# A change to a kernel

A Trainium2 kernel in raw Bass. Each change is traced through the code before it is run; then its result is given, and at the end why.

## The inputs

From the reference program:

~~~python
kernel_name = 'mk_decoder_preln_d1_seqx_r4_0c82c5'
~~~

The reference program's inputs, by name, type and shape:

~~~text
x: float32 [16, 128, 256]
ctx_1024: float32 [16, 128, 256]
mask_1x1xSxS2_bk0: bool [1, 1, 128, 128]
L0_attn_W_Q: float32 [16, 64, 256]
L0_attn_b_Q: float32 [16, 64]
L0_attn_W_K: float32 [16, 64, 256]
L0_attn_b_K: float32 [16, 64]
L0_attn_W_V: float32 [16, 64, 256]
L0_attn_b_V: float32 [16, 64]
L0_attn_W_O: float32 [16, 256, 64]
L0_attn_b_O: float32 [256]
L0_xattn_Wq: float32 [256, 256]
L0_xattn_bq: float32 [256]
L0_xattn_Wk: float32 [256, 256]
L0_xattn_bk: float32 [256]
L0_xattn_Wv: float32 [256, 256]
L0_xattn_bv: float32 [256]
L0_xattn_Wo: float32 [256, 256]
L0_xattn_bo: float32 [256]
L0_ffn_gate_w: float32 [8, 256]
L0_ffn_gate_b: float32 [8]
L0_ffn_rms_w: float32 [8]
L0_ffn_w1: float32 [8, 256, 512]
L0_ffn_b1: float32 [8, 512]
L0_ffn_w2: float32 [8, 512, 256]
L0_ffn_b2: float32 [8, 256]
~~~

## The kernel

This version passes the check below. Parts that the changes do not touch are left out, as marked.

~~~python
from collections import namedtuple
from contextlib import ExitStack
import concourse.bass as bass
from concourse import mybir
F32 = mybir.dt.float32
F32R = mybir.dt.float32r
U8 = mybir.dt.uint8
ALU = mybir.AluOpType
ACT = mybir.ActivationFunctionType
AX = mybir.AxisListType
P = 128
D = 256
KD = D // P
GROUPS = 4
TILES = 4
GT = TILES * P
QUADS = 16
PERIOD = QUADS
HEADS = 16
DH1, DH2 = 64, 16
CHUNKS1 = HEADS * DH1 // P
EXPERTS, HID = 8, 512
MCH = EXPERTS * HID // P
PIECE = 512
N1, N2 = 16, 4
LN_EPS = 1e-5
F32_EPS = 1.1920928955078125e-07
MASKED = -2.0 ** 60
# ... lines 29 to 31 left out
NBIAS = BK2 + 2
Count = namedtuple("Count", "credit per")
def nth(count, ph, g, i):
    return count.credit + GROUPS * sum(count.per[:ph]) + g * count.per[ph] + i + 1
SLOT = Count(0, (16, 16, 0))
SLOT_F1 = Count(1, (16, 16, 0))
OUT = Count(0, (16, 8, 0))
OUT_F1 = Count(1, (16, 8, 0))
PART = Count(0, (16, 0, 0))
SPLIT = Count(0, (16, 2, 0))
SPLIT_F2 = Count(2, (16, 2, 0))
SLOT_F2 = Count(2, (16, 16, 0))
SLOT_F4 = Count(4, (16, 16, 0))
QK = Count(0, (16, 4, 0))
QK_F1 = Count(1, (16, 4, 0))
VJ = Count(0, (16, 2, 0))
VJ_F1 = Count(1, (16, 2, 0))
OPROJ = Count(2, (8, 2, 0))
GRP = Count(0, (1, 1, 1))
GRP_F1 = Count(1, (1, 1, 1))
CTX = Count(0, (0, 1, 0))
MSTEP = Count(0, (0, 0, MCH))
MSTEP_F2 = Count(2, (0, 0, MCH))
MSTEP_F4 = Count(4, (0, 0, MCH))
XTE = Count(0, (KD, KD, KD))
LNST = Count(0, (TILES, TILES, TILES))
KQ_IN = 9 * 16
STAGED = 2 * 16
def build(nc, x, ctxT, mask, pieces, gateT, biases, rows, out):
    with ExitStack() as ctx:
        def sb(name, shape, dt):
            return ctx.enter_context(nc.sbuf_tensor(name, shape, dt))
        def bank(name):
            return ctx.enter_context(nc.psum_tensor(name, [P, 512], F32))
        def sem(name):
            return ctx.enter_context(nc.semaphore(name))
        arena = sb("arena", [P, MCH * 2 * PIECE], F32R)
        work = (N1 + N2) * 2 * PIECE
        def piece(i, lo, k, a, b):
            at = i * 2 * PIECE + lo * PIECE + k * 256
            return arena[:, at + a:at + b]
        def region(cols):
            nonlocal work
            at = work
            work += cols
            return arena[:, at:at + cols]
        V = region(4096).rearrange("p (r t h s c) -> p r t h s c", r=2, t=TILES, h=4, s=2)
        K = region(4096).rearrange("p (r s b h c) -> p r s b h c", r=2, s=2, b=TILES, h=2)
        Q = region(2048).rearrange("p (r s c) -> p r s c", r=2, s=2)
        AT = region(2048).rearrange("p (r s c) -> p r s c", r=2, s=2)
        assert work == MCH * 2 * PIECE
        V2 = [arena[:, at:at + 4096].rearrange("p (s t u c) -> p s t u c", s=2, t=TILES, u=8)
              for at in (0, (N1 + N2) * 2 * PIECE)]
        KEYS = (N1 + N2) * 2 * PIECE + 4096
        KP = arena[:, KEYS:KEYS + 2048].rearrange("p (r s c) -> p r s c", r=2, s=2)
        KS = arena[0:96, 4096:12288].rearrange("p (r u h t) -> p r u h t", r=2, u=4, h=2)
        QS = arena[0:96, 12288:16384].rearrange("p (r u t) -> p r u t", r=2, u=4)
        PT = sb("PT", [P, 2, 2, 512], F32R)
        XT = sb("XT", [P, 2, KD, GT], F32R)
        CT = [sb("CT", [P, 2, KD, GT], F32R)[:, :, :, :],
              arena[:, KEYS + 2048:KEYS + 4096].rearrange("p (s k t) -> p s k t", s=2, k=KD)]
        gate = sb("gate", [P, KD, 2, EXPERTS], F32R)
        probs = sb("probs", [P, 4, 512], F32)
        xs = sb("xs", [P, GROUPS * TILES, D], F32)
        xn = sb("xn", [P, TILES, D], F32)
# ... lines 97 to 110 left out
        rinv = sb("rinv", [P, 4, 4], F32)
        st = sb("st", [P, TILES, 6], F32)
        mv = sb("mv", [P, TILES, 2], F32)
        ve = sb("ve", [P, TILES], F32)
        rstd = sb("rstd", [P, TILES], F32)
        lg = sb("lg", [P, 5, TILES * EXPERTS], F32)
        gs = sb("gs", [P, 8, TILES], F32)
        oraw = sb("oraw", [P, 2, 512], F32)
        opart = sb("opart", [P, 512], F32)
        b2raw = sb("b2raw", [EXPERTS, D], F32)
        b2half = sb("b2half", [EXPERTS, 2, D], F32R)
        ones = sb("ones", [EXPERTS, P], F32R)
        stage = nc.dram_tensor("stage", (2, 2, 2, P, GT), F32, kind="Internal").ap()
        A0, A1, S0, S1, T, O, Y0, Y1 = (bank(n) for n in ("A0", "A1", "S0", "S1", "T", "O", "Y0", "Y1"))
        S, Y = (S0, S1), (Y0, Y1)
        H = (S0, S1, A0, A1)
        x_in = [sem("x_in0"), sem("x_in")]
        b_in = sem("b_in")
        b2_in = sem("b2_in")
        b2_split = sem("b2_split")
        b2_ps = sem("b2_ps")
        b2_sum = sem("b2_sum")
        ready_b = sem("ready_b")
        c_in = sem("c_in")
        w_in = [sem(f"w_in{i}") for i in range(4)]
        out_dma = sem("out_dma")
        ready = sem("ready")
        ready_v = sem("ready_v")
        w_hi = sem("w_hi")
        w_split = sem("w_split")
        e_hi = sem("e_hi")
        e_split = sem("e_split")
        scores_ps = sem("scores_ps")
        maxed = sem("maxed")
        exped = sem("exped")
        inverted = sem("inverted")
        normed = sem("normed")
        pt_ps = sem("pt_ps")
        pt_hi = sem("pt_hi")
        pt_lo = sem("pt_lo")
        pv_ps = sem("pv_ps")
        o_part = sem("o_part")
        o_sum = sem("o_sum")
# ... lines 154 to 176 left out
        act_done = sem("act_done")
        h_hi = sem("h_hi")
        h_lo = sem("h_lo")
        f2_ps = sem("f2_ps")
        lg_ps = sem("lg_ps")
# ... lines 182 to 195 left out
        LGV = 12
        XT_AT = 3
        SCORES = (7, 11)
        BOTH = (0, 1)
        QK1 = ({5: (0, BOTH), 6: (1, BOTH), 7: (2, BOTH), 8: (3, BOTH)},
               {0: (0, (0,)), 1: (0, (1,)), 4: (1, (0,)), 5: (1, (1,)),
                6: (2, (0,)), 7: (2, (1,)), 8: (3, (0,)), 11: (3, (1,))})
        V1 = ({9: (0, BOTH), 10: (1, BOTH)},
              {12: (0, (0,)), 13: (0, (1,)), 14: (1, (0,)), 15: (1, (1,))})
        XT1 = ((3, 4), (2, 3))
        ALL = tuple(range(TILES))
        STATS1 = ({0: ALL}, {-6: ALL[:2], -5: ALL[2:]})
        AGGR1 = (0, -4)
        NORM1 = ({1: ALL}, {-1: ALL[:2], 0: ALL[2:]})
        RESIDUAL1 = (QUADS + 6, QUADS + 1)
        CROSS = ((0, 1), (0, 0), (1, 0), (1, 1))
        def opening(g):
            return isinstance(g, int) and g == 0
        def steps(name, ph, g, v, lag=0):
            v -= lag
            if name == "quad":
                q = v - SCORES[ph]
                return [(q,)] if 0 <= q < QUADS else []
            if name in ("qk", "v"):
                if ph == 0:
                    j = v - XT_AT - 1
                    return [(j, BOTH)] if 0 <= j < 16 else []
                jobs = (QK1 if name == "qk" else V1)[g > 0]
                return [jobs[v]] if v in jobs else []
            if name in ("qk_out", "v_out", "qk_last", "v_last"):
                own = name.endswith("last")
                done = [j for j, halves in steps(name.split("_")[0], ph, g, v if own else v - 1)
                        if 1 in halves]
                return [(j,) for j in done if own == (ph == 0 and j == 15)]
            if name == "proj":
                q = v - SCORES[ph]
                if ph == 0:
                    return [(q // 2, (2 * (q % 2), 2 * (q % 2) + 1))] if 0 <= q < QUADS else []
                return {8: [(0, (0, 1))], 9: [(0, (2, 3))], 16: [(1, (0, 1))],
                        17: [(1, (2, 3))]}.get(q, [])
            if name in ("residual", "bias"):
                at = QUADS - 1 if ph == 0 else RESIDUAL1[g == GROUPS - 1]
                if name == "residual":
                    return [()] if v - SCORES[ph] == at else []
                part = v - SCORES[ph] - at - ((2, 0)[g == GROUPS - 1] if ph == 1 else 1)
                return [(part,)] if 0 <= part < 2 else []
            ahead = ph == 2 or ph == 1 and g > 0
            if name in ("stats", "norm"):
                tiles = (STATS1 if name == "stats" else NORM1)[ahead]
                return [(tiles[v],)] if v in tiles else []
            if name == "aggr":
                return [()] if v == AGGR1[ahead] else []
            if name in ("xt0", "xt1"):
                k = int(name[2])
                return [()] if v == (XT1[g > 0][k] if ph == 1 else XT_AT + k) else []
            if name in ("xt0_out", "xt1_out"):
                return steps(name[:3], ph, g, v - (ph == 1 and g > 0))
            if name == "ctx":
                return [(g + 1, v - 11)] if ph == 1 and g + 1 < GROUPS and 11 <= v < 15 else []
            raise ValueError(name)
        def run(order, does, ph, g, earlier, slots=PERIOD, later=()):
            for n in range(slots):
                for name, what, lags in order[earlier[0][0] if earlier and n < TURN else min(ph, 1)]:
                    for p, gg, v in [(*e, n + (i + 1) * PERIOD) for i, e in reversed([*enumerate(earlier)])] \
                            + [(ph, g, n)] + [(*e, n - PERIOD) for e in later]:
                        if p < 2 or name in ("stats", "aggr", "norm", "xt0", "xt1"):
                            for args in steps(what, p, gg, v, lags[min(p, 1)]):
                                does[name](p, gg, *args)
                if name_extra := does.get("slot"):
                    name_extra(ph, g, n)
        def attentions(eng, order, does):
            run(order, does, 0, 0, ())
            with eng.Fori(1, GROUPS) as g:
                run(order, does, 0, g, ((0, g - 1),))
            run(order, does, 1, 0, ((0, GROUPS - 1),), later=((1, 1),))
            for g in range(1, GROUPS):
                run(order, does, 1, g, ((1, g - 1), (1, g - 2))[:g],
                    later=((1, g + 1) if g + 1 < GROUPS else (2, 0),))
            run(order, does, 2, 0, ((1, GROUPS - 1), (1, GROUPS - 2)), DRAIN)
        DRAIN = 20
        TURN = 8
        LEAD = 4
        def v2(g, lo, job):
            return V2[g % 2][:, lo, 2 * job:2 * job + 2, :, :].rearrange(
                "p t u (h c) -> p (t u) h c", h=4)[:, :, 0:4:3, :]
        def bank1(g, i):
            return (A0, A1)[(i + (g == 0)) % 2]
        def v2_raw(g, job):
            return bank1(g, 4 + job)[:, :].rearrange("p (u h c) -> p u h c", h=2, c=DH2)
        def w_order(i):
            return [j for n in range(PERIOD) for j in weight_slots(n)].index(i) + 1
        def w_piece(j):
            return [i for n in range(PERIOD) for i in weight_slots(n)][j]
        def weight_slots(n):
            return {2: (0, 1, 2), 3: (3,), 4: (4,), 5: (5, 6), 6: (7, 8), 7: (9, 10),
                    8: (11, 12), 9: (13,), 10: (14,), 11: (15,), 12: (16,), 13: (17,), 14: (18,),
                    15: (19,)}.get(n, ())
        PE_ORDER = (
            (("scores", "quad", (0, 0)), ("xt1", "xt1", (0, 0)), ("proj", "proj", (4, 6)),
             ("pv", "quad", (2, 5)), ("transpose", "quad", (1, 3)), ("v", "v", (0, 0)),
             ("qk", "qk", (0, 0)), ("xt0", "xt0", (0, 0))),
            (("pv", "quad", (2, 5)), ("scores", "quad", (0, 0)), ("proj", "proj", (4, 6)),
             ("xt1", "xt1", (0, 0)), ("v", "v", (0, 0)), ("qk", "qk", (0, 0)),
             ("xt0", "xt0", (0, 0)), ("transpose", "quad", (1, 3))))
        ACT_ORDER = (
            (("probs", "quad", (2, 4)), ("xt1", "xt1_out", (0, 0)), ("v", "v_out", (0, 0)),
             ("qk", "qk_out", (0, 0)), ("exp", "quad", (0, 1)), ("out", "quad", (2, 5)),
             ("v", "v_last", (0, 0)), ("qk", "qk_last", (0, 0)), ("xt0", "xt0_out", (0, 0))),
            (("probs", "quad", (2, 4)), ("exp", "quad", (0, 1)), ("out", "quad", (2, 5)),
             ("xt1", "xt1_out", (0, 0)), ("v", "v_out", (0, 0)), ("qk", "qk_out", (0, 0)),
             ("xt0", "xt0_out", (0, 0))))
        DVE_ORDER = (
            (("inverse", "quad", (1, 2)), ("out", "quad", (3, 5)), ("probs", "quad", (2, 4)),
             ("xt1", "xt1_out", (0, 0)), ("max", "quad", (0, 0)), ("residual", "residual", (4, 6)),
             ("v", "v_out", (0, 0)), ("qk", "qk_out", (0, 0)), ("stats", "stats", (0, 0)),
             ("aggr", "aggr", (0, 0)), ("norm", "norm", (0, 0)), ("v", "v_last", (0, 0)),
             ("qk", "qk_last", (0, 0)), ("xt0", "xt0_out", (0, 0))),
            (("inverse", "quad", (1, 2)), ("probs", "quad", (2, 4)), ("out", "quad", (3, 5)),
             ("max", "quad", (0, 0)), ("xt1", "xt1_out", (0, 0)), ("v", "v_out", (0, 0)),
             ("qk", "qk_out", (0, 0)), ("xt0", "xt0_out", (0, 0)), ("stats", "stats", (0, 0)),
             ("aggr", "aggr", (0, 0)), ("norm", "norm", (0, 0)), ("residual", "residual", (4, 6))))
        POOL_ORDER = (
# ... lines 318 to 325 left out
        def _(sp):
            def tokens(g):
                sp.dma_start(xs[:, TILES * g:TILES * (g + 1), :], x[g]).then_inc(x_in[g > 0], 16)
            def context(g):
                sp.dma_start(craw[:, :].rearrange("p (k t) -> p k t", k=KD),
                             ctxT[g]).then_inc(c_in, 16)
# ... lines 332 to 334 left out
            for j in range(4, N1 + N2):
# ... lines 336 to 339 left out
                if j == 10:
                    context(0)
            def experts(g):
                for j in range(4):
                    if isinstance(g, int):
                        sp.wait_ge(w_split, N1 + N2 - 3 + j)
                    else:
                        sp.wait_ge(e_split, g * 4 + j - 3)
                    sp.dma_start(wst[:, j, :], pieces[N1 + N2 + g * 4 + j]).then_inc(w_in[j], 16)
            def stack_free(g, r):
                if opening(g):
                    sp.wait_ge(k_zero, 2 * r + 2)
                    if r:
                        sp.wait_ge(oproj, nth(OPROJ, 0, GROUPS - 1, CHUNKS1 - 1))
                    else:
                        sp.wait_ge(qk_ps, nth(QK, 0, GROUPS - 1, 15))
                else:
                    sp.wait_ge(scores_ps, nth(SLOT, 1, g, 8 * r + 7 - QUADS))
            def stack_keys(g, r):
                sp.wait_ge(qk_lo, nth(QK_F1, 1, g, CROSS.index((r, 1))))
                if g > 0:
                    sp.wait_ge(kq_in[r], KQ_IN * g)
# ... lines 362 to 370 left out
            def stack_queries(g, r):
                sp.wait_ge(qk_lo, nth(QK_F1, 1, g, CROSS.index((r, 0))))
                if g > 0:
                    sp.wait_ge(kq_in[r], KQ_IN * g)
                for s in range(2):
                    sp.dma_start(stage[r, 1, s], Q[:, r, s, :].bitcast(F32)).then_inc(q_staged, 16)
                stack_free(g, r)
                sp.wait_ge(q_staged, STAGED * (2 * g + r + 1))
                for i, s in enumerate((0, 0, 1)):
                    sp.dma_start(QS[32 * i:32 * i + 32, r, :, :].bitcast(F32),
                                 stage[r, 1, s].rearrange("(u d) t -> d u t", d=32)).then_inc(kq_in[r], 16)
# ... lines 382 to 395 left out
        def _(pe):
            def three(acc, lhs, rhs, first=True, last=True, shared=False):
                for i, (a, b) in enumerate(((0, 0), (0, 1), (1, 0))):
                    mm = pe.matmul(acc, lhs[a], rhs[b], start=first and i == 0,
                                   stop=last and i == 2, skip_group_check=shared)
                return mm
            def bank_free(g, i):
                if g > 0 and i == 0:
                    pe.wait_ge(v_lo, nth(VJ_F1, 1, g - 1, g == 1))
                elif i < 2 or (g > 0 and i == 2):
                    pe.wait_ge(xt_lo, nth(XTE, 1, g, i - (g > 0)))
                else:
                    pe.wait_ge(qk_lo, nth(QK_F1, 1, g, i - 2))
            def project_qk(ph, g, job, halves):
                if ph == 0:
                    c, is_k = job // 2, (job + 1) % 2
# ... lines 412 to 428 left out
                if 1 in halves:
                    mm.then_inc(qk_ps, 1)
            def project_v(ph, g, job, halves):
                if ph == 0:
                    pe.wait_ge(v_lo, nth(VJ_F1, ph, g, job - 1))
# ... lines 434 to 450 left out
                if 1 in halves:
                    mm.then_inc(v_ps, 1)
            def scores(ph, g, n):
                c = n // 2
                if ph == 0 and n % 2 == 0:
# ... lines 456 to 458 left out
                if ph == 1 and n == 0 and opening(g):
                    pe.wait_ge(ready_v, 2)
                pe.wait_ge(exped, nth(SLOT_F2, ph, g, n - 2))
                if ph == 1:
                    pe.sem_inc(pe_gate, 1)
# ... lines 464 to 466 left out
                for j in range(2):
# ... lines 468 to 473 left out
                    else:
                        r, u = c // 4, c % 4
                        mm = pe.matmul(acc.rearrange("p (h c) -> p h c", h=2), QS[:, r, u, at],
                                       KS[:, r, u, :, at], start=False, stop=True, skip_group_check=True)
                mm.then_inc(scores_ps, 1)
            def transpose_probs(ph, g, n):
                pe.wait_ge(normed, nth(SLOT, ph, g, n))
                pe.wait_ge(pt_lo, nth(SLOT_F1, ph, g, n - 1))
                for u in range(4):
                    mm = pe.transpose(T[:, u * P:(u + 1) * P], probs[:, n % 4, u * P:(u + 1) * P],
                                      ident[:, :])
                mm.then_inc(pt_ps, 1)
            def probs_v(ph, g, n):
                c = n // 2
                pe.wait_ge(pt_lo, nth(SLOT_F1, ph, g, n))
                if ph == 0 or n % 2 == 0:
                    pe.wait_ge(o_sum, nth(OUT_F1, ph, g, (n if ph == 0 else n // 2) - 1))
# ... lines 491 to 503 left out
                else:
                    if n < 2:
                        pe.wait_ge(v_lo, nth(VJ_F1, ph, g, n))
                    for u in range(4):
                        b, h = 2 * (n % 2) + u // 2, u % 2
                        mm = three(O[0:32, b * P:(b + 1) * P],
                                   [V2[g % 2][:, s, b, c, 32 * h:32 * h + 32] for s in (0, 1)],
                                   [PT[:, n % 2, s, u * P:(u + 1) * P] for s in (0, 1)],
                                   h == 0, h == 1)
                mm.then_inc(pv_ps, 1)
            def project_out(ph, g, c, tiles):
                chunks = CHUNKS1 if ph == 0 else 2
                if ph == 0:
# ... lines 517 to 533 left out
            def transpose_tokens(ph, g, banks, free, halves=range(KD)):
                pe.wait_ge(ln_x, nth(GRP, ph, g, 0))
                for k in halves:
                    if free[k]:
                        pe.wait_ge(*free[k])
                    for t in range(TILES):
                        mm = pe.transpose(banks[k][:, t * P:(t + 1) * P], xn[:, t, k * P:(k + 1) * P],
                                          ident[:, :])
                    mm.then_inc(xt_ps, 1)
            def transpose_group(ph, g, k):
                if ph == 0 and opening(g):
                    free = (None, None)
                elif ph == 1 and g > 0:
                    free = ((v_lo, nth(VJ_F1, 1, g - 1, g > 1)), (qk_lo, nth(QK_F1, 1, g, 0)))
                else:
                    free = ((v_lo, nth(VJ_F1, ph, g, -1)), (qk_lo, nth(QK_F1, ph, g, -1)))
                transpose_tokens(ph, g, (A1, A0), free, (k,))
            pe.wait_ge(ready, 2)
            pe.wait_ge(b2_split, 3)
            for i in range(2):
                mm = pe.matmul(Y0[:, 0:D], ones[:, :], b2half[:, i, :], start=i == 0, stop=i == 1)
            mm.then_inc(b2_ps, 1)
            attentions(pe, PE_ORDER, {
                "scores": scores, "transpose": transpose_probs, "pv": probs_v, "proj": project_out,
                "qk": project_qk, "v": project_v,
                "xt0": lambda ph, g: transpose_group(ph, g, 0),
                "xt1": lambda ph, g: transpose_group(ph, g, 1)})
            def up(g, m):
                pe.wait_ge(act_done, nth(MSTEP_F4, 2, g, m - 4))
                if m == 0:
                    pe.wait_ge(xt_lo, nth(XTE, 2, g, KD - 1))
                pe.wait_ge(e_split, m + 1)
                for k in range(KD):
                    mm = three(H[m % 4][:, :], [arena[:, m * 2 * PIECE + s * PIECE + k * P:
                                                      m * 2 * PIECE + s * PIECE + (k + 1) * P]
                                                for s in (0, 1)],
                               [XT[:, s, k, :] for s in (0, 1)], k == 0, k == KD - 1)
                mm.then_inc(f1_ps, 1)
            def down(g, m):
                pe.wait_ge(h_lo, nth(MSTEP_F4, 2, g, m))
                if m == 0:
                    pe.wait_ge(y_read, nth(GRP_F1, 2, g, -1))
                for t in range(TILES):
                    mm = three(Y[t // 2][:, (t % 2) * D:(t % 2 + 1) * D],
                               [PT[:, m % 2, s, t * P:(t + 1) * P] for s in (0, 1)],
                               [piece(m, s, 1, 0, D) for s in (0, 1)],
                               m == 0 and t % 2 == 0, m == MCH - 1, True)
                mm.then_inc(f2_ps, 1)
            def logits(g):
                pe.wait_ge(xt_lo, nth(XTE, 2, g, KD - 1))
                for t in range(TILES):
                    for i, (k, s) in enumerate(((0, 0), (0, 1), (1, 0), (1, 1))):
                        mm = pe.matmul(T[:, t * 2 * EXPERTS:(t + 1) * 2 * EXPERTS],
                                       XT[:, s, k, t * P:(t + 1) * P],
                                       gate[:, k, :, :].rearrange("p s e -> p (s e)"),
                                       start=i == 0, stop=i == 3)
                mm.then_inc(lg_ps, 1)
            def experts(g):
                last = isinstance(g, int) and g == GROUPS - 1
                for m in range(MCH + 2):
                    if m == MCH - 1 and not last:
                        transpose_tokens(2, g + 1, (T, O), ((lg_v, g * LGV + 1), None))
                    if m < MCH:
                        up(g, m)
                    if m == 1:
                        logits(g)
                    if m >= 2:
                        down(g, m - 2)
            with pe.Fori(0, GROUPS - 1) as g:
                experts(g)
            experts(GROUPS - 1)
        @block.scalar
        def _(act):
            act.dma_start(bias[:, :], biases).then_inc(b_in, 16)
            act.dma_start(rowc[:, :], rows[0:1, 0:2 * D + 2 * EXPERTS].to_broadcast(
                [P, 2 * D + 2 * EXPERTS])).then_inc(b_in, 16)
            at = 2 * D + 2 * EXPERTS
            act.dma_start(b2raw[:, :], rows[0:1, at:at + EXPERTS * D].rearrange("o (e d) -> (o e) d", e=EXPERTS)
                          ).then_inc(b2_in, 16)
            act.dma_start(msk[:, :], mask).then_inc(b_in, 16)
            act.dma_start(gst[:, :], gateT).then_inc(b_in, 16)
            def tokens_hi(ph, g, banks, halves=range(KD)):
                for k in halves:
                    act.wait_ge(xt_ps, nth(XTE, ph, g, k))
                    act.activation(XT[:, 0, k, :], banks[k][:, :], ACT.Copy).then_inc(xt_hi, 1)
            def weight_hi(i):
                j = w_order(i) - 1
                act.wait_ge(w_in[j % 4], 16 * (j // 4 + 1))
                scale = (DH1 ** -0.5 if i < N1 and i % 4 == 0 else DH2 ** -0.5 if i == N1 else 1.0)
                act.activation(arena[:, i * 2 * PIECE:i * 2 * PIECE + PIECE], wst[:, j % 4, :], ACT.Copy,
                               scale=scale).then_inc(w_hi, 1)
            def qk_evac(ph, g, job):
                if ph == 0:
                    c, is_k, bank = job // 2, (job + 1) % 2, A0
                else:
                    (c, is_k), bank = CROSS[job], bank1(g, job)
# ... lines 630 to 634 left out
                act.wait_ge(qk_ps, nth(QK, ph, g, job))
                if not is_k:
                    col = (BQ1 if ph == 0 else BQ2) + c
                    last = act.activation(Q[:, c % 2, 0, :], bank[:, :], ACT.Identity,
# ... lines 639 to 649 left out
            def v_evac(ph, g, job):
                act.wait_ge(v_ps, nth(VJ, ph, g, job))
                if ph == 0:
                    cp, t = job // 4, job % 4
                    if t == 0 and (cp > 1 or not opening(g)):
                        act.wait_ge(pv_ps, nth(SLOT_F2, ph, g, 4 * (cp - 1) - 1))
                    act.activation(V[:, cp % 2, t, :, 0, :], A1[:, 0:256].rearrange("p (h c) -> p h c", h=4),
                                   ACT.Copy).then_inc(v_hi, 1)
                else:
                    if g < 2:
                        act.wait_ge(v_zero, 4 + 2 * g)
                    else:
                        act.wait_ge(pv_ps, nth(SLOT_F2, ph, g - 2, QUADS - 1))
                    act.activation(v2(g, 0, job), v2_raw(g, job), ACT.Copy).then_inc(v_hi, 1)
            def xt_evac(ph, g, k):
                tokens_hi(ph, g, (A1, A0), (k,))
            def exp_probs(ph, g, n):
                act.wait_ge(maxed, nth(SLOT, ph, g, n))
                act.wait_ge(pt_ps, nth(SLOT_F4, ph, g, n - 4))
                for u in range(4):
                    last = act.activation(probs[:, n % 4, u * P:(u + 1) * P],
                                          S[n % 2][:, u * P:(u + 1) * P], ACT.Exp,
                                          bias=nm[:, n % 4, u:u + 1], accum_out=rsum[:, n % 4, u:u + 1])
                last.then_inc(exped, 1)
            def probs_hi(ph, g, n):
                act.wait_ge(pt_ps, nth(SLOT_F4, ph, g, n))
                act.wait_ge(pv_ps, nth(SLOT_F2, ph, g, n - 2))
                act.activation(PT[:, n % 2, 0, :], T[:, :], ACT.Copy).then_inc(pt_hi, 1)
            def out_first(ph, g, n):
                c = n // 2
                if ph == 0:
                    act.wait_ge(pv_ps, nth(SLOT_F2, ph, g, n))
                    act.activation(opart[DH1:P, :], O[DH1:P, :], ACT.Copy).then_inc(o_part, 1)
                elif n % 4 == 3:
                    r, at = c // 4, 32 * (c % 4)
                    act.wait_ge(pv_ps, nth(SLOT_F2, ph, g, n))
                    act.wait_ge(o_lo, nth(SPLIT_F2, ph, g, r - 2))
                    act.activation(oraw[at:at + 32, r, :], O[0:32, :], ACT.Identity,
                                   bias=bias[0:32, BV2 + c:BV2 + c + 1]).then_inc(o_sum, 1)
            def expert_hi(m):
                at = m * 2 * PIECE
                act.wait_ge(w_in[m % 4], 16 * ((N1 + N2 + m) // 4 + 1))
                act.activation(arena[:, at:at + PIECE], wst[:, m % 4, :], ACT.Copy).then_inc(e_hi, 1)
            def weights(ph, g, n):
                if ph == 2 and DRAIN - LEAD <= n < DRAIN:
                    if n == DRAIN - LEAD:
                        act.wait_ge(pv_ps, nth(SLOT_F2, 1, GROUPS - 1, QUADS - 1))
                    expert_hi(n - DRAIN + LEAD)
                if ph == 0 and isinstance(g, int):
                    for i in weight_slots(n):
                        weight_hi(i)
                    if n == 3:
                        act.wait_ge(b2_ps, 1)
                        act.activation(b2sum[:, :], Y0[:, 0:D], ACT.Copy).then_inc(b2_sum, 1)
                    if n == 15:
                        act.activation(gate[:, :, 0, :], gst[:, :].rearrange("p (k e) -> p k e", k=KD),
                                       ACT.Copy).then_inc(w_hi, 1)
            attentions(act, ACT_ORDER, {
                "exp": exp_probs, "probs": probs_hi, "out": out_first, "qk": qk_evac, "v": v_evac,
                "xt0": lambda ph, g: xt_evac(ph, g, 0), "xt1": lambda ph, g: xt_evac(ph, g, 1),
                "slot": weights})
            def experts(g):
                last = isinstance(g, int) and g == GROUPS - 1
                for m in range(MCH):
                    act.wait_ge(f1_ps, nth(MSTEP, 2, g, m))
                    act.wait_ge(h_lo, nth(MSTEP_F4, 2, g, m - 4))
                    act.activation(probs[:, m % 4, :], H[m % 4][:, :], ACT.Gelu,
                                   bias=bias[:, B1 + m:B1 + m + 1]).then_inc(act_done, 1)
                    act.wait_ge(act_done, nth(MSTEP_F4, 2, g, m))
                    act.wait_ge(f2_ps, nth(MSTEP_F2, 2, g, m - 2))
                    act.activation(PT[:, m % 2, 0, :], probs[:, m % 4, :], ACT.Copy).then_inc(h_hi, 1)
                    if isinstance(g, int) and g == 0 and m + LEAD < MCH:
                        expert_hi(m + LEAD)
                    if m == 12:
                        act.wait_ge(lg_v, g * LGV + 8)
                        act.activation(lg[:, 4, :], lg[:, 3, :], ACT.Exp, scale=2.0).then_inc(lg_exp, 1)
                if not last:
                    tokens_hi(2, g + 1, (T, O))
            experts(0)
            with act.Fori(1, GROUPS - 1) as g:
                experts(g)
            experts(GROUPS - 1)
        @block.vector
        def _(dve):
            def sub_lo(out_, src, hi, sem_):
                dve.tensor_tensor(out_, src, hi.bitcast(F32), ALU.subtract).then_inc(sem_, 1)
            def ln_stats(ph, g, t):
                tile_ = (g * TILES + t)
                dve.bn_stats(st[:, t, :], xs[:, tile_, :] if isinstance(tile_, int) else
                             xs[:, bass.ds(tile_, 1), :].rearrange("p a d -> p (a d)")
                             ).then_inc(ln_stat, 1)
            def ln_finish(ph, g):
                dve.wait_ge(ln_stat, nth(LNST, ph, g, TILES - 1))
                dve.sem_inc(dve_gate, 1)
                for t in range(TILES):
                    last = dve.bn_aggr(mv[:, t, :], st[:, t, :])
                last.then_inc(ln_aggr, 1)
                dve.wait_ge(ln_aggr, nth(GRP, ph, g, 0))
                dve.tensor_scalar(ve[:, :], mv[:, :, 1], LN_EPS, None, ALU.add).then_inc(ln_var, 1)
            def ln_apply(ph, g, tiles):
                dve.wait_ge(ln_rstd, nth(GRP, ph, g, 0))
                if not (ph == 0 and isinstance(g, int) and g == 0):
                    dve.wait_ge(xt_ps, nth(XTE, ph, g, -1))
                for t in tiles:
                    tile_ = g * TILES + t
                    src = xs[:, tile_, :] if isinstance(tile_, int) else \
                        xs[:, bass.ds(tile_, 1), :].rearrange("p a d -> p (a d)")
                    last = dve.tensor_scalar(xn[:, t, :], src, mv[:, t, 0:1], rstd[:, t:t + 1],
                                             ALU.subtract, ALU.mult)
                if tiles[-1] == TILES - 1:
                    last.then_inc(ln_x, 1)
            def tokens_lo(ph, g, banks, halves=range(KD)):
                for k in halves:
                    dve.wait_ge(xt_hi, nth(XTE, ph, g, k))
                    last = dve.tensor_tensor(XT[:, 1, k, :], banks[k][:, :], XT[:, 0, k, :].bitcast(F32),
                                             ALU.subtract)
                    last.then_inc(xt_lo, 1)
            def weight_lo(i):
                dve.wait_ge(w_hi, w_order(i))
                scale = (DH1 ** -0.5 if i < N1 and i % 4 == 0 else DH2 ** -0.5 if i == N1 else 1.0)
                at = i * 2 * PIECE
                dve.scalar_tensor_tensor(arena[:, at + PIECE:at + 2 * PIECE],
                                         wst[:, (w_order(i) - 1) % 4, :], scale,
                                         arena[:, at:at + PIECE].bitcast(F32), ALU.mult,
                                         ALU.subtract).then_inc(w_split, 1)
# ... lines 775 to 796 left out
            def v_low(ph, g, job):
                dve.wait_ge(v_hi, nth(VJ, ph, g, job))
                if ph == 0:
                    r, t = job // 4 % 2, job % 4
                    sub_lo(V[:, r, t, :, 1, :], A1[:, 0:256].rearrange("p (h c) -> p h c", h=4),
                           V[:, r, t, :, 0, :], v_lo)
                else:
                    sub_lo(v2(g, 1, job), v2_raw(g, job), v2(g, 0, job), v_lo)
            def constants():
                dve.wait_ge(b_in, 64)
                dve.wait_ge(ready, 2)
                dve.tensor_scalar(dropped[:, :], msk[:, :], 0.0, MASKED, ALU.is_equal, ALU.mult)
                dve.tensor_copy(identr[:, :], ident[:, :]).then_inc(ready_v, 1)
            dve.memset(mhalf[:, :], -0.5).then_inc(ready_v, 1)
            def row_max(ph, g, n):
                dve.wait_ge(scores_ps, nth(SLOT, ph, g, n))
                s3 = S[n % 2][:, :].rearrange("p (u c) -> p u c", u=4)
                dve.tensor_reduce(nm[:, n % 4, :], s3, axis=AX.X, op=ALU.max, negate=True
                                  ).then_inc(maxed, 1)
            def row_inverse(ph, g, n):
                dve.wait_ge(exped, nth(SLOT_F2, ph, g, n))
                dve.reciprocal(rinv[:, n % 4, :], rsum[:, n % 4, :]).then_inc(inverted, 1)
            def probs_low(ph, g, n):
                dve.wait_ge(pt_hi, nth(SLOT, ph, g, n))
                sub_lo(PT[:, n % 2, 1, :], T[:, :], PT[:, n % 2, 0, :], pt_lo)
            def out_sum(ph, g, n):
                c = n // 2
# ... lines 824 to 834 left out
                elif n % 4 == 1:
                    r, at = c // 4, 32 * (c % 4)
                    dve.wait_ge(pv_ps, nth(SLOT_F2, ph, g, n))
                    dve.wait_ge(o_lo, nth(SPLIT_F2, ph, g, r - 2))
                    dve.tensor_scalar(oraw[at:at + 32, r, :], O[0:32, :], bias[0:32, BV2 + c:BV2 + c + 1],
                                      None, ALU.add).then_inc(o_sum, 1)
            def add_residual(ph, g):
                dve.wait_ge(oproj, nth(OPROJ, ph, g, OPROJ.per[ph] - 1))
                for j in range(2):
                    at = g * TILES + 2 * j
                    dst = xs[:, bass.ds(at, 2), :] if not isinstance(at, int) else xs[:, at:at + 2, :]
                    last = dve.tensor_tensor(dst, Y[j][:, :].rearrange("p (t d) -> p t d", t=2), dst,
                                             ALU.add)
                last.then_inc(y_read, 1)
            def stats(ph, g, tiles):
                if ph == 0:
                    dve.wait_ge(x_in[not (isinstance(g, int) and g == 0)],
                                16 if isinstance(g, int) and g == 0 else (GROUPS - 1) * 16)
                else:
                    dve.wait_ge(x_ready, nth(GRP, ph - 1, g, 0))
                    dve.sem_inc(dve_gate, 1)
                for t in tiles:
                    ln_stats(ph, g, t)
            def xt_low(ph, g, k):
                tokens_lo(ph, g, (A1, A0), (k,))
            def expert_lo(m):
                at = m * 2 * PIECE
                dve.wait_ge(e_hi, m + 1)
                sub_lo(arena[:, at + PIECE:at + 2 * PIECE], wst[:, m % 4, :], arena[:, at:at + PIECE],
                       e_split)
            def weights(ph, g, n):
                if ph == 2 and DRAIN - LEAD <= n < DRAIN:
                    expert_lo(n - DRAIN + LEAD)
                if ph == 0 and isinstance(g, int):
                    late = weight_slots(n) if n < 8 else weight_slots(n - 1) if n > 8 else ()
                    for i in late + (weight_slots(n) if n == PERIOD - 1 else ()):
                        weight_lo(i)
                    if g == 0 and n == 12:
                        constants()
                    if n == 15:
                        dve.wait_ge(w_hi, N1 + N2 + 1)
                        sub_lo(gate[:, :, 1, :], gst[:, :].rearrange("p (k e) -> p k e", k=KD),
                               gate[:, :, 0, :], w_split)
            attentions(dve, DVE_ORDER, {
                "max": row_max, "inverse": row_inverse, "probs": probs_low, "out": out_sum,
                "qk": qk_low, "v": v_low, "residual": add_residual, "stats": stats,
                "aggr": ln_finish, "norm": ln_apply, "xt0": lambda ph, g: xt_low(ph, g, 0),
                "xt1": lambda ph, g: xt_low(ph, g, 1), "slot": weights})
            def gating(g, step):
                def after(n):
                    dve.wait_ge(lg_v, g * LGV + n)
                def l3(i):
                    return lg[:, i, :].rearrange("p (t e) -> p t e", t=TILES)
                def row(i):
                    return rowc[:, 2 * D + i * EXPERTS:2 * D + (i + 1) * EXPERTS].unsqueeze(1) \
                        .to_broadcast([P, TILES, EXPERTS])
                def col(i):
                    return gs[:, i, :].unsqueeze(2).to_broadcast([P, TILES, EXPERTS])
# ... lines 893 to 935 left out
            def finish(g):
                dve.wait_ge(f2_ps, nth(MSTEP_F2, 2, g, MCH - 1))
                if isinstance(g, int) and g == 0:
                    dve.wait_ge(b2_sum, 1)
                if not (isinstance(g, int) and g == 0):
                    dve.wait_ge(out_dma, g * 16)
                for j in range(2):
                    last = dve.tensor_tensor(yo[:, 2 * j:2 * j + 2, :],
                                             Y[j][:, :].rearrange("p (t d) -> p t d", t=2),
                                             b2sum[:, :].unsqueeze(1).to_broadcast([P, 2, D]), ALU.add)
                last.then_inc(y_read, 1)
                dve.wait_ge(y_read, nth(GRP_F1, 2, g, 0))
                dve.wait_ge(ng_done, g + 1)
                for t in range(TILES):
                    at = g * TILES + t
                    src = xs[:, at, :] if isinstance(at, int) else \
                        xs[:, bass.ds(at, 1), :].rearrange("p a d -> p (a d)")
                    last = dve.scalar_tensor_tensor(yo[:, t, :], yo[:, t, :], gs[:, 7, t:t + 1], src,
                                                    ALU.mult, ALU.add)
                last.then_inc(fin, 1)
            def experts(g):
                last = isinstance(g, int) and g == GROUPS - 1
                for m in range(MCH):
                    dve.wait_ge(h_hi, nth(MSTEP, 2, g, m))
                    sub_lo(PT[:, m % 2, 1, :], probs[:, m % 4, :], PT[:, m % 2, 0, :], h_lo)
                    if isinstance(g, int) and g == 0 and m + LEAD < MCH:
                        expert_lo(m + LEAD)
                    if 4 <= m <= 11:
                        gating(g, m - 4)
                    if 14 <= m <= 18:
                        gating(g, m - 6)
                    if not last:
                        if 20 <= m < 24:
                            if m == 20:
                                dve.wait_ge(x_ready, nth(GRP, 1, g + 1, 0))
                                dve.sem_inc(dve_gate, 1)
                            ln_stats(2, g + 1, m - 20)
                        if m == 24:
                            ln_finish(2, g + 1)
                        if m == 28:
                            ln_apply(2, g + 1, range(TILES))
                if not last:
                    tokens_lo(2, g + 1, (T, O))
                finish(g)
            experts(0)
            with dve.Fori(1, GROUPS - 1) as g:
                experts(g)
            experts(GROUPS - 1)
        @block.gpsimd
        def _(pool):
            for s, c in ((pt_ps, 4), (exped, 2), (pv_ps, 2), (pt_lo, 1), (o_sum, 1), (o_lo, 2), (oproj, 2),
                         (qk_lo, 1), (v_lo, 1), (y_read, 1), (act_done, 4), (h_lo, 4), (f2_ps, 2)):
                pool.sem_inc(s, c)
            pool.memset(ident[:, :], 0.0).then_inc(ready, 1)
# ... lines 990 to 999 left out
            def inv_sqrt(ph, g):
                if ph == 0 and isinstance(g, int) and g == 0:
                    pool.wait_ge(ready_v, 1)
                pool.wait_ge(ln_var, nth(GRP, ph, g, 0))
                pool.tensor_tensor(rstd[:, :], ve[:, :], mhalf[:, :], ALU.pow).then_inc(ln_rstd, 1)
            def normalise(ph, g, n):
                pool.wait_ge(inverted, nth(SLOT, ph, g, n))
                p3 = probs[:, n % 4, :].rearrange("p (u c) -> p u c", u=4)
                pool.tensor_tensor(p3, p3, rinv[:, n % 4, :].unsqueeze(2).to_broadcast([P, 4, P]),
                                   ALU.mult).then_inc(normed, 1)
            def out_split(ph, g, n):
                if ph == 0:
                    return n, AT[:, n // 2 % 2, :, (n % 2) * 256:(n % 2 + 1) * 256], oraw[:, n % 2, 0:256]
                return n // 8, AT[:, n // 8, :, :], oraw[:, n // 8, :]
            def out_hi(ph, g, n):
                if ph == 0 or n % 8 == 7:
                    i, to, raw = out_split(ph, g, n)
                    pool.wait_ge(o_sum, nth(OUT_F1, ph, g, n if ph == 0 else n // 2))
                    if ph == 1 or n % 2 == 0:
                        pool.wait_ge(oproj, nth(OPROJ, ph, g, (n // 2 if ph == 0 else i) - 2))
                    pool.sem_inc(pool_gate, 1)
                    pool.tensor_copy(to[:, 0, :], raw).then_inc(o_hi, 1)
            def out_low(ph, g, n):
                if ph == 0 or n % 8 == 7:
                    i, to, raw = out_split(ph, g, n)
                    pool.wait_ge(o_hi, nth(SPLIT, ph, g, i))
                    pool.tensor_tensor(to[:, 1, :], raw, to[:, 0, :].bitcast(F32),
                                       ALU.subtract).then_inc(o_lo, 1)
            def out_bias(ph, g, part):
                if part == 0:
                    pool.wait_ge(y_read, nth(GRP_F1, ph, g, 0))
                    pool.sem_inc(pool_gate, 1)
                at = g * TILES + 2 * part
                dst = xs[:, at:at + 2, :] if isinstance(at, int) else xs[:, bass.ds(at, 2), :]
                add = pool.tensor_tensor(dst, dst, rowc[:, ph * D:(ph + 1) * D].unsqueeze(1)
                                         .to_broadcast([P, 2, D]), ALU.add)
                if part == 1:
                    add.then_inc(x_ready, 1)
            def split_context(ph, g, to, part):
# ... lines 1039 to 1041 left out
                if part == 0:
                    pool.wait_ge(c_in, nth(CTX, 1, to, 0) * 16)
                    if to == 1:
                        pool.wait_ge(scores_ps, nth(SLOT, 0, GROUPS - 1, QUADS - 1))
                    if to > 1:
                        pool.wait_ge(qk_ps, nth(QK, 1, to - 2, 3))
# ... lines 1048 to 1058 left out
            def once(ph, g, n):
# ... lines 1060 to 1063 left out
                if ph == 1 and opening(g) and n in (10, 11):
                    pool.wait_ge(pv_ps, nth(SLOT_F2, 0, GROUPS - 1, QUADS - 1))
                    at = (N1 + N2) * 2 * PIECE + (n - 10) * 2048
                    pool.memset(arena[:, at:at + 2048].bitcast(F32), 0.0).then_inc(v_zero, 1)
# ... lines 1068 to 1081 left out
            def inv_rms(g):
                pool.wait_ge(lg_v, g * LGV + 4)
                pool.tensor_tensor(gs[:, 2, :], gs[:, 1, :], mhalf[:, :], ALU.pow).then_inc(lg_pow, 1)
# ... lines 1085 to 1090 left out
_OUT = (16, 128, 256)
def kernel(**inputs):
# ... lines 1093 to 1096 left out
    def halves(w):
        n = w.shape[1] // 256
        return w.reshape(2, P, n, 256).transpose(2, 1, 0, 3).reshape(n, P, PIECE)
    wq, wk, wv = (halves(f["L0_attn_W_" + c].reshape(HEADS * DH1, D).T) for c in "QKV")
    wo = f["L0_attn_W_O"].transpose(0, 2, 1).reshape(4, 2, P, D).transpose(0, 2, 1, 3).reshape(4, P, PIECE)
    first = np.stack([wq, wk, wv, wo], axis=1).reshape(N1, P, PIECE)
# ... lines 1103 to 1107 left out
    biases = np.concatenate(
        [f["L0_attn_b_Q"].reshape(8, P).T, f["L0_attn_b_K"].reshape(8, P).T, bv1]
        + [f["L0_xattn_bq"].reshape(2, P).T]
        + [np.tile(f["L0_xattn_bv"].reshape(8, 32).T, (4, 1))] + [f["L0_ffn_b1"].reshape(MCH, P).T]
# ... lines 1112 to 1120 left out
    for name, a in (("x", x), ("ctxT", ctxT), ("mask", mask), ("pieces", pieces), ("gateT", gateT),
# ... lines 1122 to 1124 left out
        args.append(nc.dram_tensor("in_" + name, a.shape, mybir.dt.from_np(a.dtype),
                                   kind="ExternalInput").ap())
    args.append(nc.dram_tensor("out_0", (GROUPS, P, TILES, D), F32, kind="ExternalOutput").ap())
# ... lines 1128 to 1131 left out
~~~

## The check

Each version is built for the chip and then run in the instruction-level simulator with its race detector on. The run must end, and the outputs must be finite and agree with the reference within bounds. A version can fail by a data race, a semaphore race, a deadlock, NaN or inf, wrong values, a read of memory that it has not written, or a refusal by the build. The simulator fills memory that was never written with NaN and refuses most reads of bytes that still belong to an earlier tile.

## Change 1, to the kernel above

~~~diff
--- before.py
+++ after.py
@@ -123,7 +123,7 @@
         stage = nc.dram_tensor("stage", (2, 2, 2, P, GT), F32, kind="Internal").ap()
         A0, A1, S0, S1, T, O, Y0, Y1 = (bank(n) for n in ("A0", "A1", "S0", "S1", "T", "O", "Y0", "Y1"))
         S, Y = (S0, S1), (Y0, Y1)
-        H = (S0, S1, A0, A1)
+        H = (A0, A1, S0, S1)
         x_in = [sem("x_in0"), sem("x_in")]
         b_in = sem("b_in")
         b2_in = sem("b2_in")
@@ -213,6 +213,7 @@
             return isinstance(g, int) and g == 0
         def steps(name, ph, g, v, lag=0):
             v -= lag
+            ahead = ph == 2 or ph == 1 and g > 0
             if name == "quad":
                 q = v - SCORES[ph]
                 return [(q,)] if 0 <= q < QUADS else []
@@ -239,7 +240,6 @@
                     return [()] if v - SCORES[ph] == at else []
                 part = v - SCORES[ph] - at - ((2, 0)[g == GROUPS - 1] if ph == 1 else 1)
                 return [(part,)] if 0 <= part < 2 else []
-            ahead = ph == 2 or ph == 1 and g > 0
             if name in ("stats", "norm"):
                 tiles = (STATS1 if name == "stats" else NORM1)[ahead]
                 return [(tiles[v],)] if v in tiles else []
@@ -247,9 +247,9 @@
                 return [()] if v == AGGR1[ahead] else []
             if name in ("xt0", "xt1"):
                 k = int(name[2])
-                return [()] if v == (XT1[g > 0][k] if ph == 1 else XT_AT + k) else []
+                return [()] if v == (XT_AT + k if ph == 0 else XT1[ahead][k]) else []
             if name in ("xt0_out", "xt1_out"):
-                return steps(name[:3], ph, g, v - (ph == 1 and g > 0))
+                return steps(name[:3], ph, g, v - ahead)
             if name == "ctx":
                 return [(g + 1, v - 11)] if ph == 1 and g + 1 < GROUPS and 11 <= v < 15 else []
             raise ValueError(name)
@@ -275,6 +275,9 @@
         DRAIN = 20
         TURN = 8
         LEAD = 4
+        FIRST_EXPERTS = 4
+        UP_AHEAD = {11: (0,), 12: (1,), 13: (2,), 14: (3,), 16: (4,)}
+        LOW_AHEAD = (0, 1)
         def v2(g, lo, job):
             return V2[g % 2][:, lo, 2 * job:2 * job + 2, :, :].rearrange(
                 "p t u (h c) -> p (t u) h c", h=4)[:, :, 0:4:3, :]
@@ -553,11 +556,6 @@
             for i in range(2):
                 mm = pe.matmul(Y0[:, 0:D], ones[:, :], b2half[:, i, :], start=i == 0, stop=i == 1)
             mm.then_inc(b2_ps, 1)
-            attentions(pe, PE_ORDER, {
-                "scores": scores, "transpose": transpose_probs, "pv": probs_v, "proj": project_out,
-                "qk": project_qk, "v": project_v,
-                "xt0": lambda ph, g: transpose_group(ph, g, 0),
-                "xt1": lambda ph, g: transpose_group(ph, g, 1)})
             def up(g, m):
                 pe.wait_ge(act_done, nth(MSTEP_F4, 2, g, m - 4))
                 if m == 0:
@@ -588,18 +586,36 @@
                                        gate[:, k, :, :].rearrange("p s e -> p (s e)"),
                                        start=i == 0, stop=i == 3)
                 mm.then_inc(lg_ps, 1)
+            def experts_ahead(ph, g, n):
+                if ph == 2:
+                    if n == 16:
+                        pe.wait_ge(pt_lo, nth(SLOT_F1, 1, GROUPS - 1, QUADS - 1))
+                        logits(0)
+                    for m in UP_AHEAD.get(n, ()):
+                        if m in (2, 3):
+                            pe.wait_ge(exped, nth(SLOT_F2, 1, GROUPS - 1, QUADS - 4 + m))
+                        up(0, m)
+            attentions(pe, PE_ORDER, {
+                "slot": experts_ahead,
+                "scores": scores, "transpose": transpose_probs, "pv": probs_v, "proj": project_out,
+                "qk": project_qk, "v": project_v,
+                "xt0": lambda ph, g: transpose_group(ph, g, 0),
+                "xt1": lambda ph, g: transpose_group(ph, g, 1)})
             def experts(g):
+                first = isinstance(g, int) and g == 0
                 last = isinstance(g, int) and g == GROUPS - 1
-                for m in range(MCH + 2):
+                lag = 6 if first else 2
+                for m in range(5 if first else 0, MCH + lag):
                     if m == MCH - 1 and not last:
                         transpose_tokens(2, g + 1, (T, O), ((lg_v, g * LGV + 1), None))
                     if m < MCH:
                         up(g, m)
-                    if m == 1:
+                    if m == 1 and not first:
                         logits(g)
-                    if m >= 2:
-                        down(g, m - 2)
-            with pe.Fori(0, GROUPS - 1) as g:
+                    if m >= lag:
+                        down(g, m - lag)
+            experts(0)
+            with pe.Fori(1, GROUPS - 1) as g:
                 experts(g)
             experts(GROUPS - 1)
         @block.scalar
@@ -691,10 +707,10 @@
                 act.wait_ge(w_in[m % 4], 16 * ((N1 + N2 + m) // 4 + 1))
                 act.activation(arena[:, at:at + PIECE], wst[:, m % 4, :], ACT.Copy).then_inc(e_hi, 1)
             def weights(ph, g, n):
-                if ph == 2 and DRAIN - LEAD <= n < DRAIN:
-                    if n == DRAIN - LEAD:
-                        act.wait_ge(pv_ps, nth(SLOT_F2, 1, GROUPS - 1, QUADS - 1))
-                    expert_hi(n - DRAIN + LEAD)
+                if ph == 2 and FIRST_EXPERTS <= n < FIRST_EXPERTS + LEAD:
+                    if n == FIRST_EXPERTS:
+                        act.wait_ge(pv_ps, nth(SLOT_F2, 1, GROUPS - 2, QUADS - 1))
+                    expert_hi(n - FIRST_EXPERTS)
                 if ph == 0 and isinstance(g, int):
                     for i in weight_slots(n):
                         weight_hi(i)
@@ -857,14 +873,20 @@
                     ln_stats(ph, g, t)
             def xt_low(ph, g, k):
                 tokens_lo(ph, g, (A1, A0), (k,))
+            def hidden_lo(g, m):
+                dve.wait_ge(h_hi, nth(MSTEP, 2, g, m))
+                sub_lo(PT[:, m % 2, 1, :], probs[:, m % 4, :], PT[:, m % 2, 0, :], h_lo)
             def expert_lo(m):
                 at = m * 2 * PIECE
                 dve.wait_ge(e_hi, m + 1)
                 sub_lo(arena[:, at + PIECE:at + 2 * PIECE], wst[:, m % 4, :], arena[:, at:at + PIECE],
                        e_split)
             def weights(ph, g, n):
-                if ph == 2 and DRAIN - LEAD <= n < DRAIN:
-                    expert_lo(n - DRAIN + LEAD)
+                if ph == 2 and FIRST_EXPERTS <= n < FIRST_EXPERTS + LEAD:
+                    expert_lo(n - FIRST_EXPERTS)
+                if ph == 2 and n == 17:
+                    for m in LOW_AHEAD:
+                        hidden_lo(0, m)
                 if ph == 0 and isinstance(g, int):
                     late = weight_slots(n) if n < 8 else weight_slots(n - 1) if n > 8 else ()
                     for i in late + (weight_slots(n) if n == PERIOD - 1 else ()):
@@ -956,8 +978,8 @@
             def experts(g):
                 last = isinstance(g, int) and g == GROUPS - 1
                 for m in range(MCH):
-                    dve.wait_ge(h_hi, nth(MSTEP, 2, g, m))
-                    sub_lo(PT[:, m % 2, 1, :], probs[:, m % 4, :], PT[:, m % 2, 0, :], h_lo)
+                    if not (isinstance(g, int) and g == 0 and m in LOW_AHEAD):
+                        hidden_lo(g, m)
                     if isinstance(g, int) and g == 0 and m + LEAD < MCH:
                         expert_lo(m + LEAD)
                     if 4 <= m <= 11:
~~~

### Trace

1. Hunks in order.
- `H` is now (A0, A1, S0, S1): step m of `up` moves to a different PSUM bank.
- `ahead` is computed at the top of `steps`.
- `xt0`/`xt1` of phase 2 move from slots 3, 4 to 2, 3, and their `_out` steps to 3, 4.
- New constants are FIRST_EXPERTS = 4, UP_AHEAD = {11:0, 12:1, 13:2, 14:3, 16:4} and LOW_AHEAD = (0, 1).
- PE: `attentions` moves below `up`, `down` and `logits`, with a slot hook `experts_ahead`. `experts(0)` is peeled with m from 5 and lag 6. The Fori starts at 1.
- ACT: `expert_hi(0..3)` goes from slots 16..19 to 4..7. The `pv_ps` wait goes from group 3 to group 2.
- DVE: `expert_lo(0..3)` moves to slots 4..7, and `hidden_lo(0, 0)` and `hidden_lo(0, 1)` to slot 17. `experts` skips those two.

2. `ahead` in phase 0: `g` can be a loop register. `ph == 2 or ph == 1 and g > 0` is False at `ph == 1`, so `g > 0` is never evaluated. Phase 0 keeps `XT_AT + k` and phase 1 keeps `XT1[g > 0]`. Closed.

3. Phase 2 transposes at slots 2, 3: is `xn` ready, and are A1 and A0 free? The last norm tiles run at v = 0, and `pe.wait_ge(ln_x, ...)` guards the read. `free` waits for v_lo 1 + 4·18 = 73 and qk_lo 1 + 4·20 = 81, the full totals. The last `v_out` of group 3 is at v = 16, slot 0, before slot 2. Closed.

4. Arena under experts 0..3: columns 0..4095 are V2[0], used by groups 0 and 2. The new wait is pv_ps 2 + 64 + 48 = 114, which is group 2 quad 15. Its pv is at v = 31, slot 15 of the previous period. Group 3 uses V2[1] from column 20480, while KS and QS lie in 4096..16383. DVE's low half follows `e_hi`. Closed.

5. Do later experts lose protection, given that the group 3 wait is gone from this hook? Expert 4 overwrites KS from column 4096. ACT has by then waited `maxed` for quad 15, hence all scores. Expert 20 overwrites V2[1]. `out_first` at quad 15 waits `pv_ps` for that quad at slot 15, before `experts(0)`. Closed by that wait.

6. Banks of the early `up` calls. m = 0 waits xt_lo 4·4 + 2 = 18, so both token banks A1 and A0 have been read; m = 1 follows it on PE. m = 2 takes S0 after `exped` of quad 14, and m = 3 takes S1 after quad 15. ACT's exp itself follows `maxed`, so the DVE read is over too. `logits(0)` takes T after pt_lo of quad 15. Each bank is ordered.

7. Semaphores for `up(0, 0..3)`: `e_split` needs 1..4. DVE gives these at slots 4..7, after ACT's `e_hi`. Does DVE reach those slots without needing PE slot 11? Scores of group 3 end at slot 10, and the DVE work of slots 4..7 needs only PE work of those slots or earlier. The SP main program is left out, but its `experts` waits are for w_split 17..20, long reached. These four pass.

8. `up(0, 4)` in PE slot 16. Its waits are `act_done` >= 4 + 0 + 1 = 5 and `pe.wait_ge(e_split, m + 1)`, which is 5. Who makes the fifth increment of `e_split`? `expert_lo` is its printed incrementer. The DVE hook calls `expert_lo(n - FIRST_EXPERTS)` only for n in 4..7, so m = 0..3. The next call is `expert_lo(m + LEAD)` with m = 0, inside DVE `experts(0)`. That comes after all 20 DRAIN slots on DVE. The credits that Pool adds do not include `e_split`.

9. Can DVE reach `experts(0)` while PE stands in slot 16? The residual of group 3 is at v - 6 - 11 = RESIDUAL1[True] = 17, so v = 34 and slot 18. It does `dve.wait_ge(oproj, nth(OPROJ, ph, g, OPROJ.per[ph] - 1))`: 2 + 32 + 6 + 1 + 1 = 42. With credit 2, that is the last of the 40 counted projections.

10. When does PE issue that projection? In `proj`, q = v - 6 - 11, and job 1 is at q = 16 and 17, so v = 33 and 34, slots 17 and 18. Both follow the slot 16 hook in PE's program. The body of `project_out` is partly left out, but neither call for job 1 can occur before slot 17.

11. Does anything else on DVE stop first? Slot 17 runs `hidden_lo(0, 0)` and `hidden_lo(0, 1)`. ACT finishes its slots, does gelu 0, and waits f2_ps >= 2 + 0 - 2 + 1 = 1, met by the credit 2. It gives h_hi 1, then `expert_hi(4)`. The wst refill for piece 4 needs e_split >= 4 + 0 - 3 = 1, already met. Step 1 of ACT is similar. So DVE passes slot 17 and stops at slot 18 on `oproj`.

12. The cycle is closed: PE slot 16 waits for e_split 5, which lies behind DVE slot 18. DVE slot 18 waits for oproj 42, which lies behind PE slot 16. Both are in-order instruction streams, so timing does not help. `act_done` 5 does arrive and does not matter.

13. Remaining place: PE `experts(0)` with lag 6. At m = 6, `up(0, 6)` waits e_split >= 7 before `down(0, 0)`. DVE calls `expert_lo(6)` in m = 2 after `hidden_lo(0, 2)`, which needs h_hi 3. ACT gives that after f2_ps >= 2 + 2 - 2 + 1 = 3, which is `down(0, 0)`. This is a second cycle, again independent of schedule; `LEAD` = 4 is too short for a lag of 6. It would be met only if the first were absent.

14. Weighing. The bank swap, the early expert split and the `exped` guards all close, so no race is found before slot 16. The first certain fault is the PE/DVE cycle over `e_split` and `oproj`, with a second one behind it. The forecast is a deadlock in the drain of the cross-attention phase.

Verdict before the run: it deadlocks (chance of passing: 3 in 100).

### Result

The version deadlocked.

~~~text
DeadlockException: Deadlock detected!
simulate(): machine quiescent with 31 timeline(s) still parked — deadlock:
  core 0 I-10864: parked on SemWait { wait: SyncWait { sync_type: semaphore, id: 146, ant_name: Some("y_read"), wait_mode: sem_ge_imm, wait_value: Some(9), wait_reg: None }, receive_overhead_ns: 8 }
  core 0 I-10907: parked on SemWait { wait: SyncWait { sync_type: semaphore, id: 119, ant_name: Some("e_split"), wait_mode: sem_ge_reg, wait_value: None, wait_reg: Some("SP_tmp_282") }, receive_overhead_ns: 0 }
  core 0 I-4097: parked on SemWait { wait: SyncWait { sync_type: semaphore, id: 119, ant_name: Some("e_split"), wait_mode: sem_ge_imm, wait_value: Some(5), wait_reg: None }, receive_overhead_ns: 29 }
  core 0 I-7620: parked on SemWait { wait: SyncWait { sync_type: semaphore, id: 157, ant_name: Some("f2_ps"), wait_mode: sem_ge_imm, wait_value: Some(3), wait_reg: None }, receive_overhead_ns: 8 }
[cut]
~~~

## Trying a fix

Steps 8 to 12: I-4097 awaiting `e_split` 5 is `up(0, 4)`; Pool's `y_read` 9 awaits the residual. Step 13 is the second cycle. Similarly, lag 6 leaves the `MCH - 1` transposes before `down(0, 26)`, which `ln_apply` needs. Repair: earlier low halves, lag 5, later transposes. The message is cut.

~~~diff
--- before.py
+++ after.py
@@ -605,7 +605,7 @@
                 first = isinstance(g, int) and g == 0
                 last = isinstance(g, int) and g == GROUPS - 1
-                lag = 6 if first else 2
+                lag = 5 if first else 2
                 for m in range(5 if first else 0, MCH + lag):
-                    if m == MCH - 1 and not last:
+                    if m == MCH + lag - 3 and not last:
                         transpose_tokens(2, g + 1, (T, O), ((lg_v, g * LGV + 1), None))
                     if m < MCH:
@@ -888,4 +888,5 @@
                     for m in LOW_AHEAD:
                         hidden_lo(0, m)
+                        expert_lo(m + LEAD)
                 if ph == 0 and isinstance(g, int):
                     late = weight_slots(n) if n < 8 else weight_slots(n - 1) if n > 8 else ()
@@ -981,6 +982,6 @@
                     if not (isinstance(g, int) and g == 0 and m in LOW_AHEAD):
                         hidden_lo(g, m)
-                    if isinstance(g, int) and g == 0 and m + LEAD < MCH:
-                        expert_lo(m + LEAD)
+                        if isinstance(g, int) and g == 0 and m + LEAD < MCH:
+                            expert_lo(m + LEAD)
                     if 4 <= m <= 11:
                         gating(g, m - 4)
~~~

DVE slot 17 now gives `e_split` 5 and 6 before the `oproj` wait; ACT supplies both high halves on credit. With lag 5, `up(0, m)` needs at most `down(0, m - 6)`, already issued. Group 0 transposes at m = 34, after `down(0, 28)`; `ln_apply` needs only 26. Other groups keep `MCH - 1`. Each expert is split once. The remaining risk is a race in the early experts, or a left-out wait, that the deadlock hid. Chance of passing: 80 in 100.

The patched version passed the check.

The run confirms that the patched version ends with right values in the simulator; it was not run on a chip. The patch cures the fault: DVE supplies experts 4 and 5 before the residual. It gives up one step of the lag, 5 for 6, and puts the residual behind those two splits. The lag and the later transposes were not tested singly, so neither hunk is proven alone.

## Why change 1 failed

The code decides it: an increment must not lie behind a wait that needs work which the waiter issues only after its own wait. Before the change PE issued every `up` after its whole drain, so no projection stood behind an expert, and a lag of 2 kept `down` close enough for both experts and transposes. A chip would hang too; the Trainium skill's page on debugging hangs names unsatisfiable semaphore waits as a cause.

The trace in hindsight. The forecast was right. Steps 8 to 12 decided it; DVE's place at `oproj` 42 rests on the code, not on a printed message line.

Step 1 is false in "their `_out` steps to 3, 4": they already ran in slots 3 and 4 and stay there.

Step 13's second cycle recounts correctly but was not run. The patched version lacks it: with lag 5, `down(0, 0)` comes before `up(0, 6)`. The trace missed a third cycle, also not run: at m = 31 with lag 6 the transposes for group 1 need `f2_ps` 29 when 27 is reached. In the patched version they stand at m = 34, where it is 31.

Steps 9 and 10 touch the partly left-out `project_out`: the printed `proj` slots place its calls, but its increment of `oproj` is not printed; step 7 leans on left-out SP lines.

To carry over. When work is hoisted ahead of other work in its own engine's program, or its lag is lengthened, recount for each hoisted wait which trip of the producing engine gives the increment, and what that engine must pass first. Do this for every wait in the stretched loop, side jobs such as the next group's transposes included.
